# GNN + quantised FFN layer: the wait that lets the FFN integer buffers be rewritten, and the low half of the attention output

A Trainium2 kernel in raw Bass, reviewed for correctness before it was run.

## The reference

~~~python
import numpy as np
import jax
import jax.numpy as jnp
def _softmax(x, axis=-1):
    return jax.nn.softmax(x, axis=axis)
def _gelu(x):
    return jax.nn.gelu(x, approximate=True)
def _silu(x):
    return jax.nn.silu(x)
def _sigmoid(x):
    return jax.nn.sigmoid(x)
def _layernorm(x, axis=-1, eps=1e-05):
    m = jnp.mean(x, axis=axis, keepdims=True)
    v = jnp.var(x, axis=axis, keepdims=True)
    return (x - m) / jnp.sqrt(v + eps)
def _scatter_add(tgt, idx, src, axis=0):
    return tgt.at[idx].add(src)
def _segment_sum(src, seg, n):
    return jax.ops.segment_sum(src, seg, n)
kernel_name = 'mk_gnn_ffn_d1_gnn_r8_fc57de'
def setup_inputs(seed: int=0):
    np.random.seed(seed)
    _w = jnp.asarray
    def _rec_inputs():
        import jax
        import jax.numpy as jnp
        _gk = jax.random.key(seed)
        x = -0.0005963 + 1.001 * jax.random.normal(jax.random.fold_in(_gk, 1), (384, 1024), jnp.float32)
        _s = jax.random.randint(jax.random.fold_in(_gk, 2), (3072,), 0, 384, jnp.int32)
        _d = jax.random.randint(jax.random.fold_in(_gk, 3), (3072,), 0, 384, jnp.int32)
        _loop = jnp.arange(384, dtype=jnp.int32)
        src = jnp.concatenate([_s, _d, _loop])
        dst = jnp.concatenate([_d, _s, _loop])
        _o = jnp.argsort(dst, stable=True)
        src = src[_o]
        dst = dst[_o]
        edge_type_5 = jax.random.randint(jax.random.fold_in(_gk, 12), (6528,), 0, 5, jnp.int32)
        return (x, src, dst, edge_type_5)
    x, src, dst, edge_type_5 = _rec_inputs()
    def _L0_gnn_setup():
        import jax, jax.numpy as jnp
        import numpy as np
        N = 384
        E = 12288
        IN_F = 1024
        OUT_F = 1024
        H = 16
        D = OUT_F // H
        NUM_ETYPES = 4
        def _build_mask(edge_index, edge_type, edge_type_weights, dtype):
            src, dst = (edge_index[0], edge_index[1])
            w = jax.nn.softplus(edge_type_weights)
            mask = jnp.full((N, N), -jnp.inf, dtype=dtype)
            mask = mask.at[src, dst].set(w[edge_type - 1])
            diag = jnp.diagonal(mask)
            idx = jnp.arange(N)
            mask = mask.at[idx, idx].set(jnp.where(jnp.isneginf(diag), w[3], diag))
            return mask
        key = jax.random.key(seed)
        ks = jax.random.split(key, 20)
        p = lambda k, shape: jax.random.normal(k, shape, dtype=jnp.float32) * 0.02
        return {'x': jax.random.normal(ks[0], (N, IN_F), dtype=jnp.float32), 'edge_index': jax.random.randint(ks[1], (2, E), 0, N), 'edge_type': jax.random.randint(ks[2], (E,), 1, NUM_ETYPES + 1), 'edge_type_weights': jnp.ones((NUM_ETYPES,), jnp.float32) + 0.1 * jax.random.normal(ks[3], (NUM_ETYPES,), dtype=jnp.float32), 'wq': p(ks[4], (OUT_F, IN_F)), 'bq': p(ks[5], (OUT_F,)), 'wk': p(ks[6], (OUT_F, IN_F)), 'bk': p(ks[7], (OUT_F,)), 'wv': p(ks[8], (OUT_F, IN_F)), 'bv': p(ks[9], (OUT_F,)), 'wiq': p(ks[10], (OUT_F, OUT_F)), 'biq': p(ks[11], (OUT_F,)), 'wik': p(ks[12], (OUT_F, OUT_F)), 'bik': p(ks[13], (OUT_F,)), 'wiv': p(ks[14], (OUT_F, OUT_F)), 'biv': p(ks[15], (OUT_F,)), 'wo': p(ks[16], (OUT_F, OUT_F)), 'bo': p(ks[17], (OUT_F,))}
    _L0_gnn_all = _L0_gnn_setup()
    _L0_gnn_in = {k: v for k, v in _L0_gnn_all.items() if k in ('edge_type_weights', 'wq', 'bq', 'wk', 'bk', 'wv', 'bv', 'wiq', 'biq', 'wik', 'bik', 'wiv', 'biv', 'wo', 'bo')}
    del _L0_gnn_all
    def _L0_ffn_setup():
        import jax, jax.numpy as jnp
        import numpy as np
        QMAX = 127.0
        def _ste_round(v):
            return v + jax.lax.stop_gradient(jnp.round(v) - v)
        def _act_fake_quant(x, clip_factor):
            scale = jax.nn.sigmoid(clip_factor) * jnp.max(jnp.abs(x)) / QMAX
            return jnp.clip(_ste_round(x / scale), -QMAX - 1.0, QMAX) * scale
        def _weight_fake_quant(w):
            scale = jnp.max(jnp.abs(w), axis=1, keepdims=True) / QMAX
            return jnp.clip(_ste_round(w / scale), -QMAX - 1.0, QMAX) * scale
        key = jax.random.key(seed)
        k1, k2, k3, k4 = jax.random.split(key, 4)
        B, S, H, I = (8, 1024, 1024, 352)
        return {'x': jax.random.normal(k1, (B, S, H), dtype=jnp.float32), 'clip_x': jnp.full((1,), 4.0, dtype=jnp.float32), 'clip_down': jnp.full((1,), 4.0, dtype=jnp.float32), 'w_gate': jax.random.normal(k2, (I, H), dtype=jnp.float32) * 0.02, 'w_up': jax.random.normal(k3, (I, H), dtype=jnp.float32) * 0.02, 'w_down': jax.random.normal(k4, (H, I), dtype=jnp.float32) * 0.02}
    _L0_ffn_all = _L0_ffn_setup()
    _L0_ffn_in = {k: v for k, v in _L0_ffn_all.items() if k in ('clip_x', 'clip_down', 'w_gate', 'w_up', 'w_down')}
    del _L0_ffn_all
    return {'x': x, 'src': src, 'dst': dst, 'edge_type_5': edge_type_5, 'L0_gnn_edge_type_weights': _L0_gnn_in['edge_type_weights'], 'L0_gnn_wq': _L0_gnn_in['wq'], 'L0_gnn_bq': _L0_gnn_in['bq'], 'L0_gnn_wk': _L0_gnn_in['wk'], 'L0_gnn_bk': _L0_gnn_in['bk'], 'L0_gnn_wv': _L0_gnn_in['wv'], 'L0_gnn_bv': _L0_gnn_in['bv'], 'L0_gnn_wiq': _L0_gnn_in['wiq'], 'L0_gnn_biq': _L0_gnn_in['biq'], 'L0_gnn_wik': _L0_gnn_in['wik'], 'L0_gnn_bik': _L0_gnn_in['bik'], 'L0_gnn_wiv': _L0_gnn_in['wiv'], 'L0_gnn_biv': _L0_gnn_in['biv'], 'L0_gnn_wo': _L0_gnn_in['wo'], 'L0_gnn_bo': _L0_gnn_in['bo'], 'L0_ffn_clip_x': _L0_ffn_in['clip_x'], 'L0_ffn_clip_down': _L0_ffn_in['clip_down'], 'L0_ffn_w_gate': _L0_ffn_in['w_gate'], 'L0_ffn_w_up': _L0_ffn_in['w_up'], 'L0_ffn_w_down': _L0_ffn_in['w_down']}
def reference(x, src, dst, edge_type_5, L0_gnn_edge_type_weights, L0_gnn_wq, L0_gnn_bq, L0_gnn_wk, L0_gnn_bk, L0_gnn_wv, L0_gnn_bv, L0_gnn_wiq, L0_gnn_biq, L0_gnn_wik, L0_gnn_bik, L0_gnn_wiv, L0_gnn_biv, L0_gnn_wo, L0_gnn_bo, L0_ffn_clip_x, L0_ffn_clip_down, L0_ffn_w_gate, L0_ffn_w_up, L0_ffn_w_down):
    import jax
    import jax.numpy as jnp
    def _L0_gnn_ref(x, edge_index, edge_type, edge_type_weights, wq, bq, wk, bk, wv, bv, wiq, biq, wik, bik, wiv, biv, wo, bo):
        import jax, jax.numpy as jnp
        import numpy as np
        N = 384
        E = 12288
        IN_F = 1024
        OUT_F = 1024
        H = 16
        D = OUT_F // H
        NUM_ETYPES = 4
        def _build_mask(edge_index, edge_type, edge_type_weights, dtype):
            src, dst = (edge_index[0], edge_index[1])
            w = jax.nn.softplus(edge_type_weights)
            mask = jnp.full((N, N), -jnp.inf, dtype=dtype)
            mask = mask.at[src, dst].set(w[edge_type - 1])
            diag = jnp.diagonal(mask)
            idx = jnp.arange(N)
            mask = mask.at[idx, idx].set(jnp.where(jnp.isneginf(diag), w[3], diag))
            return mask
        q = x @ wq.T + bq
        k = x @ wk.T + bk
        v = x @ wv.T + bv
        q2 = (q @ wiq.T + biq).reshape(N, H, D).transpose(1, 0, 2)
        k2 = (k @ wik.T + bik).reshape(N, H, D).transpose(1, 0, 2)
        v2 = (v @ wiv.T + biv).reshape(N, H, D).transpose(1, 0, 2)
        mask = _build_mask(edge_index, edge_type, edge_type_weights, x.dtype)
        scale = 1.0 / np.sqrt(D).astype(np.float32)
        scores = jnp.einsum('hnd,hmd->hnm', q2, k2) * scale + mask[None]
        attn = jax.nn.softmax(scores, axis=-1)
        out = jnp.einsum('hnm,hmd->hnd', attn, v2)
        out = out.transpose(1, 0, 2).reshape(N, OUT_F)
        return out @ wo.T + bo
    def _L0_ffn_ref(x, clip_x, clip_down, w_gate, w_up, w_down):
        import jax, jax.numpy as jnp
        import numpy as np
        QMAX = 127.0
        def _ste_round(v):
            return v + jax.lax.stop_gradient(jnp.round(v) - v)
        def _act_fake_quant(x, clip_factor):
            scale = jax.nn.sigmoid(clip_factor) * jnp.max(jnp.abs(x)) / QMAX
            return jnp.clip(_ste_round(x / scale), -QMAX - 1.0, QMAX) * scale
        def _weight_fake_quant(w):
            scale = jnp.max(jnp.abs(w), axis=1, keepdims=True) / QMAX
            return jnp.clip(_ste_round(w / scale), -QMAX - 1.0, QMAX) * scale
        xq = _act_fake_quant(x, clip_x[0])
        gate = jnp.einsum('bsh,ih->bsi', xq, _weight_fake_quant(w_gate))
        up = jnp.einsum('bsh,ih->bsi', xq, _weight_fake_quant(w_up))
        h = _act_fake_quant(jax.nn.silu(gate) * up, clip_down[0])
        return jnp.einsum('bsi,hi->bsh', h, _weight_fake_quant(w_down))
    edge_index = jnp.stack([src, dst])
    x = x + _L0_gnn_ref(_layernorm(x, axis=-1), edge_index, edge_type_5, L0_gnn_edge_type_weights, L0_gnn_wq, L0_gnn_bq, L0_gnn_wk, L0_gnn_bk, L0_gnn_wv, L0_gnn_bv, L0_gnn_wiq, L0_gnn_biq, L0_gnn_wik, L0_gnn_bik, L0_gnn_wiv, L0_gnn_biv, L0_gnn_wo, L0_gnn_bo)
    x = x + _L0_ffn_ref(_layernorm(x, axis=-1)[None], L0_ffn_clip_x, L0_ffn_clip_down, L0_ffn_w_gate, L0_ffn_w_up, L0_ffn_w_down)[0]
    return x
_drawn_inputs = setup_inputs
def setup_inputs(seed=0):
    import zlib
    import numpy as np
    out = dict(_drawn_inputs(seed))
    spreads = {}
    factors = {'L0_gnn_edge_type_weights': 5.653,
     'L0_gnn_wq': 4.047,
     'L0_gnn_bq': 8.0,
     'L0_gnn_wk': 4.03,
     'L0_gnn_bk': 8.0,
     'L0_gnn_bv': 4.995,
     'L0_gnn_wiq': 4.0,
     'L0_gnn_biq': 8.0,
     'L0_gnn_wik': 4.014,
     'L0_gnn_bik': 8.0,
     'L0_gnn_biv': 3.63}
    for name, (base, spread) in spreads.items():
        noise = np.random.default_rng([zlib.crc32(name.encode()), seed]).standard_normal(out[name].shape)
        drawn = base * np.exp(spread * noise) if base else spread * noise
        out[name] = jnp.asarray(drawn.astype(out[name].dtype))
    for name, factor in factors.items():
        out[name] = (out[name] * factor).astype(out[name].dtype)
    return out
~~~

## The kernel before

This version gave wrong values:

~~~text
output 0 (384, 1024): relative error 4.984e-02 (under 2e-2 is asked for); farthest at (254, 102): -0.18555288016796112 for 0.07829328626394272
~~~

Parts that the change does not touch are left out, as marked.

~~~python
from contextlib import ExitStack
import concourse.bass as bass
from concourse import mybir
F32 = mybir.dt.float32
F32R = mybir.dt.float32r
BF16 = mybir.dt.bfloat16
F16 = mybir.dt.float16
I32 = mybir.dt.int32
ALU = mybir.AluOpType
ACT = mybir.ActivationFunctionType
X_AXIS = mybir.AxisListType.X
P = 128
N = 384
NT = N // P
C = 1024
KT = C // P
PAIRS = 8
D = 64
HC = C // 2
E = 6528
EPS = 7
EC = 8 * EPS
ONE_HOT = (7, 6, 6, 7)
I_F = 352
I_TILES = [(0, P), (P, P), (2 * P, I_F - 2 * P)]
IT = len(I_TILES)
RING = 4
STAGE = 2
CV, CIV, CQ, CK, CPAIR, CO = 0, 8, 16, 24, 32, 48
CHUNKS = 56
AHEAD = 2
MAGIC = 1.5 * 2.0 ** 23
NO_EDGE = -1e30
QMAX = 127.0
LN_EPS = 1e-5
SCALE = 1.0 / D ** 0.5
BIAS_V, BIAS_Q, BIAS_K, BIAS_IQ, BIAS_IK, BIAS_IV = (KT * i for i in range(6))
CODE_LOW = -108
def gnn_ffn(nc, x, weights, biases, bias_o, edge_cols, edge_rows, edge_w, clips,
            w_gate_up, w_down, key_rows, down_scale_row, out):
    with ExitStack() as ctx:
        def sb(name, shape, dt):
            return ctx.enter_context(nc.sbuf_tensor(name, shape, dt))
        def sem(name):
            return ctx.enter_context(nc.semaphore(name))
        X = sb("X", [P, NT, C], F32)
        XT = [sb(f"XT{i}", [P, KT, N], F32R) for i in range(2)]
        AT = [sb(f"AT{i}", [P, KT, N], F32R) for i in range(2)]
        QT = [sb(f"QT{i}", [P, KT, N], F32R) for i in range(2)]
# ... lines 50 to 53 left out
        PT = [[sb(f"PT{h}{i}", [P, NT, N], F32R) for i in range(2)] for h in range(2)]
        QP = [[sb(f"QP{h}{i}", [P, N], F32R) for i in range(2)] for h in range(2)]
        KP = [sb(f"KP{i}", [P, N], F32R) for i in range(2)]
        VP = [sb(f"VP{i}", [P, NT, P], F32R) for i in range(2)]
        guT = sb("guT", [P, KT, 2 * I_F], BF16)
        wdT = sb("wdT", [P, IT, C], BF16)
        ident = sb("ident", [P, P], F32)
        wide = sb("wide", [P, 5 * P], BF16)
        tri = sb("tri", [P, P], BF16)
        iota = sb("iota", [P, N], F16)
        ones = sb("ones", [1, P], F32)
        bias = sb("bias", [P, 6 * KT], F32)
        edges = sb("edges", [P, 3, EC], I32)
        edge_row = sb("edge_row", [EC, 2, P], I32)
# ... lines 68 to 77 left out
        smx = sb("smx", [P, 4, 2 * NT], F32)
        wsc = sb("wsc", [P, 4, 2 * IT], F32)
        kinds = sb("kinds", [P, 4], F32)
        dsc = sb("dsc", [P, 4, KT], F32)
        ds_row = key_row[0:KT, :]
        gmx = sb("gmx", [P, 20], F32)
        PS = ctx.enter_context(nc.psum_tensor("PS", [P, 8, HC], F32))
        PROJ, TPOSE, SCORE, OUT = 0, 2, 4, 6
        ACC = 4
        key_bc = scratch[:, 0:2 * EPS * P].rearrange("p (b e j) -> p b e j", b=2, e=EPS)
        same = scratch[:, 2 * EPS * P:2 * EPS * P + EPS * P // 2].bitcast(BF16).rearrange("p (e j) -> p e j", e=EPS)
        onehot = scratch[:, 0:EPS * N].bitcast(BF16).rearrange("p (e s n) -> p e s n", e=EPS, s=2)
        gu_in = scratch[:, 0:2 * C].rearrange("p (b c) -> p b c", b=2)
        dn_in = scratch[:, 2 * C:2 * C + 2 * I_F].rearrange("p (b c) -> p b c", b=2)
        at = 2 * C + 2 * I_F
        gu_q = scratch[:, at:at + C // 2].bitcast(BF16)
        dn_q = scratch[:, at + C // 2:at + C // 2 + I_F // 2].bitcast(BF16)
        SM = [scratch[:, h * NT * N:(h + 1) * NT * N].rearrange("p (t n) -> p t n", t=NT) for h in range(2)]
        mask = scratch[:, 2 * NT * N:3 * NT * N].rearrange("p (t n) -> p t n", t=NT)
        bo_bc = V2[:, 1, :]
        xqT = scratch[:, 0:KT * N // 2].bitcast(BF16).rearrange("p (k n) -> p k n", k=KT)
        hid = scratch[:, KT * N // 2:KT * N // 2 + IT * N].rearrange("p (i n) -> p i n", i=IT)
        xq = stage[:, :, :].rearrange("p s c -> p (s c)")[:, 0:NT * C // 2].bitcast(BF16).rearrange(
            "p (t c) -> p t c", t=NT)
        ds_bc = stage[:, 0, :]
        down = stage[:, 1, :].rearrange("p (b c) -> p b c", b=2)
        sig = [V2[:, b, 0:N] for b in range(2)]
        hq = V2[:, 2, 0:IT * N // 2].bitcast(BF16).rearrange("p (i n) -> p i n", i=IT)
        iota_i = scratch[:, 3 * C:3 * C + N].bitcast(I32)
        gu_ps = PS[:, 2, :].bitcast(BF16).rearrange("p (k i) -> p k i", k=KT)
        dn_ps = PS[:, 3, :].bitcast(BF16)[:, 0:IT * P].rearrange("p (i o) -> p i o", i=IT)
        def xq_ps(b):
            return PS[:, b, :].bitcast(BF16)[:, 0:2 * N].rearrange("p (k n) -> p k n", k=2)
# ... lines 111 to 139 left out
        ffn_in = [sem(f"ffn_in{i}") for i in range(2)]
        ffn_q = sem("ffn_q")
        ffn_full = sem("ffn_full")
        ffn_evac = sem("ffn_evac")
        s_full = sem("s_full")
        s_seen = sem("s_seen")
# ... lines 146 to 152 left out
        o_high = sem("o_high")
        o_low = sem("o_low")
        soft_in = sem("soft_in")
        ds_turned = sem("ds_turned")
# ... lines 157 to 187 left out
        def _(sp):
            def load(c, slot):
                sp.dma_start(stage[:, slot, :], weights[bass.ds(c, 1), :, :].rearrange("c p n -> p (c n)")
                             ).then_inc(stage_in[slot], 16)
            def load_ffn(i, j):
                slot = j % 2
                sp.wait_ge(ffn_q, 4 * i + (j + 1))
                if j < IT:
                    sp.dma_start(gu_in[:, slot, :], w_gate_up[bass.ds(IT * i + j, 1), :, :].rearrange("s p n -> p (s n)")
                                 ).then_inc(ffn_in[slot], 16)
                sp.dma_start(dn_in[:, slot, :], w_down[bass.ds(4 * i + j, 1), :, :].rearrange("s p n -> p (s n)")
                             ).then_inc(ffn_in[slot], 16)
            for t in (0, 2):
# ... lines 201 to 214 left out
            with sp.Fori(0, 4) as i:
                for j in range(2):
                    sp.wait_ge(key_used, 2 * i + (j + 1))
                    sp.dma_start(key_bc[:, j, :, :],
                                 key_rows[bass.ds((2 * i + j) * EPS, EPS), :].unsqueeze(0).to_broadcast([P, EPS, P])
                                 ).then_inc(key_in[j], 16)
                    sp.wait_ge(w_low, 2 * i + (j + 3))
# ... lines 222 to 241 left out
        def _(pool):
# ... lines 243 to 259 left out
            def low(c, slot):
                pool.wait_ge(w_high, c + 1)
                pool.tensor_tensor(ring[1][:, slot, :], stage[:, slot % STAGE, :],
                                   ring[0][:, slot, :].bitcast(F32), ALU.subtract).then_inc(w_low, 1)
            with pool.Fori(0, 8) as i:
                for j in range(4):
# ... lines 266 to 268 left out
            def pair_v(u):
                pool.wait_ge(vp_high, u + 1)
                pool.tensor_tensor(VP[1][:, :, :], V2[:, :, bass.ds(u * P, P)],
                                   VP[0][:, :, :].bitcast(F32), ALU.subtract).then_inc(vp_low, 1)
            with pool.Fori(0, 3) as i:
                for b in range(2):
# ... lines 275 to 284 left out
        def _(act):
# ... lines 286 to 288 left out
            act.dma_start(edges[:, :, :], edge_cols).then_inc(edges_in, 16)
            act.dma_start(bias[:, :], biases).then_inc(small_in, 16)
            act.dma_start(ew[:, 0, :], edge_w.rearrange("(a n) -> a n", a=1).to_broadcast([P, 4])
                          ).then_inc(small_in, 16)
# ... lines 293 to 310 left out
            chain.step(act.activation(ew[:, 2, :], ew[:, 1, :], ACT.Exp, scale=-1.0))
            act.activation(ew[:, 3, :], ew[:, 2, :], ACT.Ln, bias=1.0).then_inc(soft_in, 1)
            act.activation(clip[:, 1, :], clip[:, 0, :], ACT.Exp, scale=-1.0).then_inc(soft_in, 1)
            def early(dst, chunk0, bias0):
                with act.Fori(0, 2) as i:
                    for j in range(4):
                        high(2 * i + ((chunk0 + AHEAD + j) // 2), 4 * i + (chunk0 + AHEAD + j), (j + AHEAD) % RING)
                        act.wait_ge(w_used, 4 * i + (RING + chunk0 + j + 1))
                        act.activation(dst[0][:, bass.ds(4 * i + j, 1), :].rearrange("p k n -> p (k n)"),
                                       PS[:, PROJ + j % 2, 0:N], ACT.Identity,
                                       bias=bias[:, bass.ds(4 * i + (bias0 + j), 1)]).then_inc(proj_high, 1)
            early(AT, CV, BIAS_V)
            act.wait_ge(bo_added, 1)
            with act.Fori(0, 2) as i:
                for j in range(4):
                    high(2 * i + ((CIV + AHEAD + j) // 2), 4 * i + (CIV + AHEAD + j), (j + AHEAD) % RING)
                    act.wait_ge(ffn_full, 4 * i + (j + 1))
                    if j < IT:
                        i0, iw = I_TILES[j]
                        act.activation(guT[:, :, bass.ds(I_F * i + i0, iw)], gu_ps[:, :, 0:iw], ACT.Copy)
                    for t, (_, iw) in enumerate(I_TILES):
                        ins = act.activation(wdT[0:iw, t, bass.ds(4 * P * i + j * P, P)], dn_ps[0:iw, t, :], ACT.Copy)
                    ins.then_inc(ffn_evac, 1)
                act.wait_ge(w_used, 4 * i + (RING + CIV + 4))
                for m in range(NT):
                    act.activation(V2[:, m, bass.ds(i * HC, HC)], PS[:, ACC + m, :], ACT.Copy).then_inc(acc_free, 1)
            early(QT, CQ, BIAS_Q)
            early(AT, CK, BIAS_K)
            def q_high(t):
                act.wait_ge(w_used, 2 * t + (RING + CPAIR + 1))
                for h in range(2):
                    r = slice(h * D, h * D + D)
                    ins = act.activation(QP[h][0][r, :], PS[r, PROJ, 0:N], ACT.Identity,
                                         bias=bias[r, bass.ds(t + BIAS_IQ, 1)])
                ins.then_inc(proj_high, 1)
            def k_high(t):
                act.wait_ge(w_used, 2 * t + (RING + CPAIR + 2))
                act.activation(KP[0][:, :], PS[:, PROJ + 1, 0:N], ACT.Identity,
                               bias=bias[:, bass.ds(t + BIAS_IK, 1)]).then_inc(proj_high, 1)
            def v_high(u):
                act.wait_ge(o_full, 2 * u + 1)
                act.activation(VP[0][:, :, :], V2[:, :, bass.ds(u * P, P)],
                               ACT.Copy).then_inc(vp_high, 1)
            def exps(p, h):
                act.wait_ge(nb_ready, 2 * p + (h + 1))
                for m in range(NT):
                    ins = act.activation(SM[h][:, m, :], SM[h][:, m, :], ACT.Exp, scale=SCALE,
                                         bias=smx[:, 1, h * NT + m:h * NT + m + 1],
                                         accum_out=smx[:, 2, h * NT + m:h * NT + m + 1])
                ins.then_inc(exp_done, 1)
            def o_take(u, h):
                r = slice(h * D, h * D + D)
                act.wait_ge(o_full, 2 * u + (h + 2))
                act.activation(XT[0][r, bass.ds(u, 1), :].rearrange("p k n -> p (k n)"), PS[r, OUT + h, 0:N],
                               ACT.Identity, bias=bias[r, bass.ds(u + BIAS_IV, 1)]).then_inc(o_high, 1)
            def probs_high(u):
                for h in range(2):
# ... lines 368 to 410 left out
            act.wait_ge(scales_ready, 1)
            for i in range(IT):
                act.wait_ge(gu_full, i + 1)
                iw = I_TILES[i][1]
                act.activation(sig[i % 2][0:iw, :], PS[0:iw, 2 * (i % 2), 0:N], ACT.Exp,
                               scale=wsc[0:iw, 3, i:i + 1]).then_inc(sig_ready, 1)
        @block.tensor
        def _(pe):
# ... lines 419 to 469 left out
            def ffn_turn(i, j):
                pe.wait_ge(ffn_q, 4 * i + (j + 3))
                pe.wait_ge(ffn_evac, 4 * i + (j + 1))
                if j < IT:
                    iw = I_TILES[j][1]
                    for k in range(KT):
                        pe.transpose(gu_ps[:, k, 0:iw], gu_q[0:iw, k * P:(k + 1) * P], wide[0:iw, 2 * P:2 * P + iw])
                for t, (i0, iw) in enumerate(I_TILES):
                    ins = pe.transpose(dn_ps[0:iw, t, :], dn_q[:, i0:i0 + iw], wide[:, 2 * P:3 * P])
                ins.then_inc(ffn_full, 1)
            pe.wait_ge(proj_low, 8 + 2)
            wide_product(CIV, AT, 0, ffn_turn)
            pe.wait_ge(ffn_evac, 8 + 1)
            pe.transpose(PS[0:KT, TPOSE, 0:P], dsc[:, 1, :], ident[:, :]).then_inc(ds_turned, 1)
            pe.wait_ge(acc_free, 3 * NT)
            pe.wait_ge(diag_ready, 1)
# ... lines 486 to 520 left out
            def weigh(u, h):
                pe.wait_ge(vp_low, u + 1)
                pe.wait_ge(t_low, 6 * u + (8 + 3 * h + 3 + 2))
                pe.wait_ge(o_low, 2 * u + (h + 1))
                for m in range(NT):
                    ins = passes(PS[:, OUT + h, 0:N], [VP[s][:, m, :] for s in range(2)],
                                 [PT[h][s][:, m, :] for s in range(2)], m == 0, m == NT - 1)
                ins.then_inc(o_full, 1)
# ... lines 529 to 573 left out
            pair(7, None, None, False, False)
            pe.wait_ge(o_low, 16 + 2)
            wide_product(CO, XT, 2)
            def reduce_max(n, col):
# ... lines 578 to 593 left out
            pe.wait_ge(xqt_evac, KT // 2)
            for i in range(IT):
                if i >= 2:
                    pe.wait_ge(gu_free, i - 1)
# ... lines 598 to 605 left out
            for m in range(NT):
                for hf in range(2):
                    t = 2 * m + hf
                    if t == 0:
                        pe.wait_ge(hq_ready, IT)
                    if t >= 4:
                        pe.wait_ge(d_free, t - 3)
                    for i in range(IT):
                        iw = I_TILES[i][1]
                        ins = pe.matmul(PS[:, 4 + t % 4, :], hq[0:iw, i, m * P:(m + 1) * P],
                                        wdT[0:iw, i, hf * HC:(hf + 1) * HC], start=(i == 0), stop=(i == IT - 1))
                    ins.then_inc(d_full, 1)
        @block.vector
        def _(dve):
            chain = Chain(dve, dve_chain)
            dve.sem_inc(t_low, 2)
            dve.sem_inc(proj_low, 2)
            dve.sem_inc(acc_free, NT)
            dve.sem_inc(key_used, 2)
            dve.sem_inc(ffn_q, 2)
            dve.sem_inc(ffn_evac, 1)
            dve.sem_inc(s_free, 2)
            dve.sem_inc(o_low, 2)
            def norm(n):
                for m in range(NT):
                    v, root, inv, two = (rs[:, c, m:m + 1] for c in range(4))
                    if n == 0:
                        dve.wait_ge(x_in[m], 16)
                    for g in range(2):
                        chain.link(dve.bn_stats(stats[:, m, g, :], X[:, m, g * HC:(g + 1) * HC]))
                    chain.join()
                    chain.step(dve.bn_aggr(mv[:, m, :], stats[:, m, :, :].rearrange("p a b -> p (a b)")))
                    dve.tensor_scalar(v, mv[:, m, 1:2], LN_EPS, None, ALU.add).then_inc(var_ready, 1)
                    dve.wait_ge(root_ready, NT * n + m + 1)
                    chain.step(dve.reciprocal(inv, root))
                    chain.step(dve.scalar_tensor_tensor(two, inv, v, root, ALU.mult, ALU.add))
                    chain.step(dve.tensor_scalar(two, two, 0.5, None, ALU.mult))
                    chain.step(dve.reciprocal(inv, two))
                    dve.tensor_scalar(V2[:, m, :], X[:, m, :], mv[:, m, 0:1], inv,
                                      ALU.subtract, ALU.mult).then_inc(y_ready, 1)
            norm(0)
            dve.wait_ge(edges_in, 2 * 16)
            dve.scalar_tensor_tensor(key_row[:, :], edge_row[:, 0, :], float(N), edge_row[:, 1, :],
                                     ALU.mult, ALU.add).then_inc(keys_made, 1)
            def t_rest(tau, bank, high, low):
                dve.wait_ge(t_high, tau + 1)
                dve.tensor_tensor(low, PS[:, bank, 0:N], high.bitcast(F32), ALU.subtract).then_inc(t_low, 1)
            for k in range(KT):
                t_rest(k, k, XT[0][:, k, :], XT[1][:, k, :])
            SRC, DST, KEY, TYP, NEG, VAL = range(6)
            chain.link(dve.tensor_copy(ecol[:, SRC, :], edges[:, 0, :]))
            chain.link(dve.tensor_copy(ecol[:, DST, :], edges[:, 1, :]))
            chain.step(dve.tensor_scalar(ecol[:, TYP, :], edges[:, 2, :], 4.0, -1.0, ALU.min, ALU.add))
            chain.link(dve.scalar_tensor_tensor(ecol[:, KEY, :], ecol[:, SRC, :], float(N), ecol[:, DST, :],
                                                ALU.mult, ALU.add))
            chain.step(dve.tensor_scalar(ecol[:, NEG, :], ecol[:, TYP, :], 0.0, 4.0, ALU.is_lt, ALU.mult))
            chain.step(dve.tensor_tensor(ecol[:, TYP, :], ecol[:, TYP, :], ecol[:, NEG, :], ALU.add))
            chain.step(dve.tensor_scalar(ecol[:, TYP, :], ecol[:, TYP, :], 0.25, 1.0, ALU.mult, ALU.add))
            dve.wait_ge(consts, 10)
            chain.step(dve.tensor_scalar(code_e[:, :], code_e[:, :], 23, None, ALU.logical_shift_left))
            chain.link(dve.tensor_tensor(ecol[:, VAL, :], ecol[:, TYP, :], code_e[:, :].bitcast(F32), ALU.mult))
            chain.link(dve.tensor_copy(iota[:, :], iota_i))
            chain.link(dve.memset(gmx[:, 16:16 + IT], 0.0))
            dve.tensor_scalar(diag[:, :], ident[:, :], 1.75 * 2.0 ** (CODE_LOW - 4), None,
                              ALU.mult).then_inc(diag_ready, 1)
            for h in range(2):
                r = slice((1 - h) * D, (1 - h) * D + D)
                for s in range(2):
                    chain.link(dve.memset(QP[h][s][r, :].bitcast(F32), 0.0))
            def tile_low(a, k, b, dst, col):
                dve.wait_ge(proj_high, a + 1)
                at_k = [dst[s][:, bass.ds(k, 1), :].rearrange("p k n -> p (k n)") for s in range(2)]
                dve.scalar_tensor_tensor(at_k[1], PS[:, PROJ + b, 0:N], bias[:, bass.ds(col, 1)],
                                         at_k[0].bitcast(F32), ALU.add, ALU.subtract).then_inc(proj_low, 1)
            base = chain.n
            with dve.Fori(0, 2) as i:
                for j in range(4):
                    s = 4 * i + j
                    chain.n = 8 * i + (base + 2 * j)
                    dve.wait_ge(key_in[j % 2], 32 * i + 16 * (j // 2 + 1))
                    cols = bass.ds(s * EPS, EPS)
                    dve.wait_ge(key_used, s + 2)
                    chain.step(dve.tensor_tensor(same[:, :, :], key_bc[:, j % 2, :, :],
                                                 ecol[:, KEY, cols].unsqueeze(2).to_broadcast([P, EPS, P]),
                                                 ALU.is_equal))
                    chain.step(dve.tensor_tensor(same[:, :, :], same[:, :, :],
                                                 tri[:, :].unsqueeze(1).to_broadcast([P, EPS, P]), ALU.mult))
                    dve.tensor_reduce(dup[:, cols], same[:, :, :], X_AXIS, ALU.max).then_inc(key_used, 1)
                    tile_low(4 * i + j, s, j % 2, AT, s + BIAS_V)
            chain.n = base + 16
            dve.wait_ge(key_used, 8 + 2)
            chain.step(dve.tensor_scalar(dup[:, :], dup[:, :], -1.0, 1.0, ALU.mult, ALU.add))
            chain.step(dve.tensor_tensor(ecol[:, VAL, :], ecol[:, VAL, :], dup[:, :], ALU.mult))
            dve.wait_ge(bc_in, 16)
            for m in range(NT):
                ins = dve.tensor_tensor(X[:, m, :], X[:, m, :], bo_bc, ALU.add)
            ins.then_inc(bo_added, 1)
            def to_ints(src, q, sc, col, turned):
                chain.step(dve.tensor_reduce(sc[:, 0, col], src, X_AXIS, ALU.max, apply_absolute_value=True))
                chain.step(dve.tensor_scalar(sc[:, 1, col], sc[:, 0, col], 1.0 / QMAX, None, ALU.mult))
                chain.step(dve.reciprocal(sc[:, 2, col], sc[:, 1, col]))
                chain.step(dve.tensor_scalar(src, src, sc[:, 2, col], MAGIC, ALU.mult, ALU.add))
                dve.wait_ge(ffn_full, turned)
                return dve.tensor_scalar(q, src, MAGIC, None, ALU.subtract)
            base = chain.n
            with dve.Fori(0, 2) as i:
                for j in range(4):
                    chain.n = 28 * i + (base + 8 * j)
                    dve.wait_ge(ffn_in[j % 2], [64 * i + 32, 48 * i + 32, 64 * i + 64, 48 * i + 48][j])
                    if j < IT:
                        to_ints(gu_in[:, j % 2, :], gu_q, wsc, bass.ds(IT * i + j, 1), 4 * i + j)
                    to_ints(dn_in[:, j % 2, :], dn_q, dsc, bass.ds(4 * i + j, 1), 4 * i + j).then_inc(ffn_q, 1)
            chain.n = base + 56
            dve.wait_ge(ds_turned, 1)
            dve.tensor_copy(ds_row[:, :], PS[0:KT, TPOSE, 0:P]).then_inc(ds_made, 1)
            dve.wait_ge(ffn_full, 8)
            with dve.Fori(0, 2) as i:
                for j in range(4):
                    before = sum(ONE_HOT) * i + (sum(ONE_HOT[:j]) - ONE_HOT[j - 1])
                    for s in range(ONE_HOT[j]):
                        e = sum(ONE_HOT) * i + (sum(ONE_HOT[:j]) + s)
                        dve.wait_ge(oh_used, before + (s + 1 + EPS))
                        dve.tensor_scalar(onehot[:, s, 0, :], iota[:, :], ecol[:, SRC, bass.ds(e, 1)],
                                          ecol[:, VAL, bass.ds(e, 1)], ALU.is_equal, ALU.mult)
                        dve.tensor_scalar(onehot[:, s, 1, :], iota[:, :], ecol[:, DST, bass.ds(e, 1)],
                                          None, ALU.is_equal).then_inc(oh_ready, 1)
                    tile_low(4 * i + (8 + j), 4 * i + j, j % 2, QT, 4 * i + (BIAS_Q + j))
            dve.wait_ge(soft_in, 2)
            chain.step(dve.scalar_tensor_tensor(ew[:, 4, :], ew[:, 0, :], 0.0, ew[:, 3, :], ALU.max, ALU.add))
            chain.step(dve.tensor_scalar(ew[:, 5, :], ew[:, 4, :], 1.0 / SCALE, None, ALU.mult))
            chain.step(dve.tensor_scalar(clip[:, 2, :], clip[:, 1, :], 1.0, None, ALU.add))
            chain.step(dve.reciprocal(clip[:, 3, :], clip[:, 2, :]))
            chain.step(dve.tensor_scalar(clip[:, 2, :], clip[:, 3, :], 1.0 / QMAX, None, ALU.mult))
            code = PS[:, ACC:ACC + NT, 0:N]
            dve.wait_ge(code_full, 1)
            kind = SM[0].bitcast(I32)
            chain.step(dve.tensor_scalar(kind, code.bitcast(I32), 21, 3, ALU.logical_shift_right, ALU.bitwise_and))
            chain.step(dve.tensor_scalar(mask, code, 0.0, NO_EDGE, ALU.is_equal, ALU.mult))
            base = chain.n
            with dve.Fori(0, 4) as w:
                chain.n = 2 * w + base
                tile_low(2 * w + 16, 2 * w, 0, AT, 2 * w + BIAS_K)
                chain.step(dve.tensor_scalar(SM[1], kind, kinds[:, bass.ds(w, 1)], ew[:, 5, bass.ds(w, 1)],
                                             ALU.is_equal, ALU.mult))
                tile_low(2 * w + 17, 2 * w + 1, 1, AT, 2 * w + (BIAS_K + 1))
                chain.step(dve.tensor_tensor(mask, mask, SM[1], ALU.add))
            chain.n = base + 8
            def q_low(t):
                dve.wait_ge(proj_high, 2 * t + 25)
                for h in range(2):
                    r = slice(h * D, h * D + D)
                    ins = dve.scalar_tensor_tensor(QP[h][1][r, :], PS[r, PROJ, 0:N], bias[r, bass.ds(t + BIAS_IQ, 1)],
                                                   QP[h][0][r, :].bitcast(F32), ALU.add, ALU.subtract)
                ins.then_inc(proj_low, 1)
            def k_low(t):
                dve.wait_ge(proj_high, 2 * t + 26)
                dve.scalar_tensor_tensor(KP[1][:, :], PS[:, PROJ + 1, 0:N], bias[:, bass.ds(t + BIAS_IK, 1)],
                                         KP[0][:, :].bitcast(F32), ALU.add, ALU.subtract).then_inc(proj_low, 1)
            def masked(p, m):
                for h in range(2):
                    dve.wait_ge(s_full, 6 * p + (2 * m + h + 1))
                    dve.sem_inc(s_seen, 1)
                    dve.tensor_tensor_reduce(SM[h][:, m, :], PS[:, SCORE + h, 0:N], mask[:, m, :], 1.0, -3e38,
                                             ALU.add, ALU.max, smx[:, 0, h * NT + m:h * NT + m + 1]
                                             ).then_inc(s_free, 1)
            def negate(p):
                dve.wait_ge(s_free, 6 * p + (6 + 2))
                for h in range(2):
                    hs = slice(h * NT, (h + 1) * NT)
                    dve.tensor_scalar(smx[:, 1, hs], smx[:, 0, hs], -SCALE, None, ALU.mult).then_inc(nb_ready, 1)
            def normalise(p, h):
                hs = slice(h * NT, (h + 1) * NT)
                dve.wait_ge(exp_done, 2 * p + (h + 1))
                chain.step(dve.reciprocal(smx[:, 3, hs], smx[:, 2, hs]))
                for m in range(NT):
                    ins = dve.tensor_scalar(SM[h][:, m, :], SM[h][:, m, :], smx[:, 3, h * NT + m:h * NT + m + 1],
                                            None, ALU.mult)
                ins.then_inc(p_ready, 1)
            def o_rest(u, h):
                r = slice(h * D, h * D + D)
                at_u = [XT[s][r, bass.ds(u, 1), :].rearrange("p k n -> p (k n)") for s in range(2)]
                dve.wait_ge(o_high, 2 * u + (h + 1))
                dve.tensor_tensor(at_u[1], PS[r, OUT + h, 0:N], at_u[0].bitcast(F32), ALU.subtract
                                  ).then_inc(o_low, 1)
            q_low(0)
            k_low(0)
            masked(0, 0)
            masked(0, 1)
            masked(0, 2)
            negate(0)
            q_low(1)
            normalise(0, 0)
            normalise(0, 1)
            k_low(1)
            def pair(u, scores=True, proj=True):
                for h in range(2):
                    for m in range(NT):
                        t_rest(6 * u + (8 + 3 * h + m), TPOSE + (h * NT + m) % 2, PT[h][0][:, m, :], PT[h][1][:, m, :])
                if scores:
                    masked(u + 1, 0)
                    masked(u + 1, 1)
                    masked(u + 1, 2)
                    negate(u + 1)
                o_rest(u, 0)
                if proj:
                    q_low(u + 2)
                if scores:
                    normalise(u + 1, 0)
                    normalise(u + 1, 1)
                o_rest(u, 1)
                if proj:
                    k_low(u + 2)
            base = chain.n
            with dve.Fori(0, 3) as i:
                for b in range(2):
                    chain.n = 4 * i + (base + 2 * b)
                    pair(2 * i + b)
            chain.n = base + 12
            pair(6, True, False)
            pair(7, False, False)
            with dve.Fori(0, 2) as i:
                dve.wait_ge(w_used, 4 * i + (RING + CO + 4))
                for m in range(NT):
                    dve.tensor_tensor(X[:, m, bass.ds(i * HC, HC)], PS[:, ACC + m, :],
                                      X[:, m, bass.ds(i * HC, HC)], ALU.add).then_inc(acc_free, 1)
            dve.wait_ge(acc_free, 5 * NT)
            norm(1)
            dve.wait_ge(y_ready, 2 * NT)
            def greatest(n, cols, col):
                chain.join()
                dve.tensor_reduce(gmx[0:cols.shape[0], col:col + 1], cols, X_AXIS, ALU.max).then_inc(red_t, 1)
                dve.wait_ge(red_b, 2 * n + 1)
                dve.tensor_reduce(gmx[0:1, 8:9], PS[0:1, TPOSE, 0:cols.shape[0]], X_AXIS, ALU.max).then_inc(red_m, 1)
                dve.wait_ge(red_b, 2 * n + 2)
                chain.step(dve.tensor_tensor(gmx[:, 9 + n:10 + n], PS[:, TPOSE + 1, 0:1], clip[:, 2, n:n + 1], ALU.mult))
                chain.step(dve.reciprocal(gmx[:, 11 + n:12 + n], gmx[:, 9 + n:10 + n]))
            for m in range(NT):
                chain.link(dve.tensor_reduce(gmx[:, 1 + m:2 + m], V2[:, m, :], X_AXIS, ALU.max,
                                             apply_absolute_value=True))
            greatest(0, gmx[:, 1:4], 0)
            def quantise(src, dst, col):
                chain.step(dve.tensor_scalar(src, src, gmx[:src.shape[0], col:col + 1], QMAX, ALU.mult, ALU.min))
                chain.step(dve.tensor_scalar(src, src, -QMAX - 1.0, MAGIC, ALU.max, ALU.add))
                return dve.tensor_scalar(dst, src, MAGIC, None, ALU.subtract)
            for hf in range(2):
                for m in range(NT):
                    quantise(V2[:, m, hf * HC:(hf + 1) * HC], xq[:, m, hf * HC:(hf + 1) * HC], 11
                             ).then_inc(xq_ready, 1)
            chain.step(dve.tensor_scalar(wsc[:, 2, :], wsc[:, 1, :], gmx[:, 9:10], None, ALU.mult))
            dve.tensor_scalar(wsc[:, 3, :], wsc[:, 2, :], -1.0, None, ALU.mult).then_inc(scales_ready, 1)
            for i in range(IT):
                iw = I_TILES[i][1]
                g, u = PS[0:iw, 2 * (i % 2), 0:N], PS[0:iw, 2 * (i % 2) + 1, 0:N]
                ht = hid[0:iw, i, :]
                sg = sig[i % 2][0:iw, :]
                dve.wait_ge(sig_ready, i + 1)
                chain.step(dve.tensor_scalar(sg, sg, 1.0, None, ALU.add))
                chain.step(dve.reciprocal(sg, sg))
                chain.step(dve.scalar_tensor_tensor(ht, g, wsc[0:iw, 2, i:i + 1], sg, ALU.mult, ALU.mult))
                dve.scalar_tensor_tensor(ht, u, wsc[0:iw, 2, IT + i:IT + i + 1], ht, ALU.mult, ALU.mult
                                         ).then_inc(gu_free, 1)
                dve.wait_ge(gu_free, i + 1)
                chain.link(dve.tensor_reduce(gmx[0:iw, 16 + i:17 + i], ht, X_AXIS, ALU.max, apply_absolute_value=True))
            chain.join()
            greatest(1, gmx[:, 16:16 + IT], 4)
            for i, (_, iw) in enumerate(I_TILES):
                quantise(hid[0:iw, i, :], hq[0:iw, i, :], 12).then_inc(hq_ready, 1)
            dve.wait_ge(dsbc_in, 16)
            for m in range(NT):
                for hf in range(2):
                    t = 2 * m + hf
                    cs = slice(hf * HC, (hf + 1) * HC)
                    dve.wait_ge(d_full, t + 1)
                    if t >= 2:
                        dve.wait_ge(y_out, t - 1)
                    dve.scalar_tensor_tensor(down[:, hf, :], PS[:, 4 + t % 4, :], gmx[:, 10:11],
                                             ds_bc[:, cs], ALU.mult, ALU.mult).then_inc(d_free, 1)
                    dve.wait_ge(d_free, t + 1)
                    dve.tensor_tensor(X[:, m, cs], X[:, m, cs], down[:, hf, :], ALU.add).then_inc(y_out, 1)
NAMES = ["x", "weights", "biases", "bias_o", "edge_cols", "edge_rows", "edge_w", "clips",
         "w_gate_up", "w_down"]
def layout(x, src, dst, edge_type_5, L0_gnn_edge_type_weights, L0_gnn_wq, L0_gnn_bq, L0_gnn_wk, L0_gnn_bk,
# ... lines 888 to 897 left out
    biases = np.concatenate([np.asarray(b).reshape(KT, P) for b in
                             (L0_gnn_bv, L0_gnn_bq, L0_gnn_bk, L0_gnn_biq, L0_gnn_bik, L0_gnn_biv)]).T
    ones = np.ones((IT * P - I_F, C), np.float32)
    edge = [np.concatenate([np.asarray(a, np.int32), np.full(EC * P - E, f, np.int32)]).reshape(EC, P)
            for a, f in ((src, -1), (dst, -1), (edge_type_5, 1))]
    return {
# ... lines 904 to 909 left out
        "w_gate_up": np.concatenate([np.asarray(L0_ffn_w_gate), ones, np.asarray(L0_ffn_w_up), ones]
                                    ).reshape(2 * IT, P, C),
        "w_down": np.asarray(L0_ffn_w_down).reshape(KT, P, I_F),
    }
def kernel(**inputs):
# ... lines 915 to 919 left out
    args = [nc.dram_tensor(f"in_{n}", arrays[f"in_{n}"].shape, mybir.dt.from_np(arrays[f"in_{n}"].dtype),
                           kind="ExternalInput").ap() for n in NAMES]
    key_rows = nc.dram_tensor("key_rows", (EC, P), F32, kind="Internal").ap()
    down_scale_row = nc.dram_tensor("down_scale_row", (C,), F32, kind="Internal").ap()
    out = nc.dram_tensor("out", (N, C), F32, kind="ExternalOutput").ap()
# ... lines 925 to 928 left out
~~~

## The change

The kernel keeps float32 accuracy by splitting each operand into an F32R high half and an F32R remainder. The remainder of the attention output is now taken against `PS + biv`, the same quantity that ScalarE rounds into `XT[0]`, so the two halves sum to the biased output. In the weight quantisation that runs beside the V product, VectorE now rewrites `gu_q` and `dn_q` only after the previous chunk has been turned by TensorE and copied out of PSUM by ScalarE.

~~~diff
--- before.py
+++ after.py
@@ -704,18 +704,18 @@
                 chain.step(dve.tensor_reduce(sc[:, 0, col], src, X_AXIS, ALU.max, apply_absolute_value=True))
                 chain.step(dve.tensor_scalar(sc[:, 1, col], sc[:, 0, col], 1.0 / QMAX, None, ALU.mult))
                 chain.step(dve.reciprocal(sc[:, 2, col], sc[:, 1, col]))
                 chain.step(dve.tensor_scalar(src, src, sc[:, 2, col], MAGIC, ALU.mult, ALU.add))
-                dve.wait_ge(ffn_full, turned)
+                dve.wait_ge(ffn_evac, turned)
                 return dve.tensor_scalar(q, src, MAGIC, None, ALU.subtract)
             base = chain.n
             with dve.Fori(0, 2) as i:
                 for j in range(4):
                     chain.n = 28 * i + (base + 8 * j)
                     dve.wait_ge(ffn_in[j % 2], [64 * i + 32, 48 * i + 32, 64 * i + 64, 48 * i + 48][j])
                     if j < IT:
-                        to_ints(gu_in[:, j % 2, :], gu_q, wsc, bass.ds(IT * i + j, 1), 4 * i + j)
-                    to_ints(dn_in[:, j % 2, :], dn_q, dsc, bass.ds(4 * i + j, 1), 4 * i + j).then_inc(ffn_q, 1)
+                        to_ints(gu_in[:, j % 2, :], gu_q, wsc, bass.ds(IT * i + j, 1), 4 * i + (j + 1))
+                    to_ints(dn_in[:, j % 2, :], dn_q, dsc, bass.ds(4 * i + j, 1), 4 * i + (j + 1)).then_inc(ffn_q, 1)
             chain.n = base + 56
             dve.wait_ge(ds_turned, 1)
             dve.tensor_copy(ds_row[:, :], PS[0:KT, TPOSE, 0:P]).then_inc(ds_made, 1)
             dve.wait_ge(ffn_full, 8)
@@ -784,10 +784,10 @@
             def o_rest(u, h):
                 r = slice(h * D, h * D + D)
                 at_u = [XT[s][r, bass.ds(u, 1), :].rearrange("p k n -> p (k n)") for s in range(2)]
                 dve.wait_ge(o_high, 2 * u + (h + 1))
-                dve.tensor_tensor(at_u[1], PS[r, OUT + h, 0:N], at_u[0].bitcast(F32), ALU.subtract
-                                  ).then_inc(o_low, 1)
+                dve.scalar_tensor_tensor(at_u[1], PS[r, OUT + h, 0:N], bias[r, bass.ds(u + BIAS_IV, 1)],
+                                         at_u[0].bitcast(F32), ALU.add, ALU.subtract).then_inc(o_low, 1)
             q_low(0)
             k_low(0)
             masked(0, 0)
             masked(0, 1)
~~~

## The check

The check is the build for the chip, then a run in the instruction-level simulator with its race detector on. The run must end, and the outputs must be finite and agree with the reference within bounds. The ways it can end:

A. it passes
B. a data race: two accesses to the same memory (SBUF, PSUM or DRAM) that nothing orders, a PSUM bank conflict among them
C. a semaphore race: a wait that different increments can meet, or an increment or clear that is not ordered with a wait and can change what the wait sees
D. deadlock or hang: instructions wait on each other for ever, whether the build finds the cycle, the simulator stops, or the run times out
E. NaN or inf turns up in an output or on the way
F. wrong values: finite, but they differ from the reference by more than the check allows
G. a read of memory that was never written or still holds another tile's data, or an access out of bounds
H. the build refuses the kernel: no space, an operand or instruction that the hardware rules do not allow, or a check of the builder such as low-precision accumulation
I. the chip stops the program with an error

## The review, before the run

**Attention output, `o_take` / `o_rest`.** ScalarE writes `XT[0] = r(PS + biv)` through `ACT.Identity` with `bias[r, u + BIAS_IV]`. The old remainder was `PS - XT[0]`, so high plus low gave `PS` and `biv` vanished before the `wo` product. The new form `(PS + bias) - XT[0]` restores it.

The operand order of `scalar_tensor_tensor` (in0, scalar, in1, op0, op1) matches `q_low`, `k_low` and `tile_low`, which have the same shape. The column agrees with `o_take`. V2 gets no bias earlier, so `biv` is not counted twice, and softmax rows sum to one.

**Legality of the new instruction.** There is one PSUM tensor, one SBUF tensor and one pointer scalar. The Trainium skill's PSUM page allows one PSUM tensor input and does not count pointer scalars. All operands start at partition 0 or 64 together. The F32R output matches `q_low`.

**Ordering of `o_rest`.** `dve.wait_ge(o_high, 2 * u + (h + 1))` still precedes it and `o_low` still follows. `bias` has been read by VectorE since the first `tile_low`, behind ScalarE's `proj_high`.

**`gu_q`, `dn_q` reuse.** Let g = 4i + j. VectorE writes chunk g after `ffn_evac >= g + 1`. One of those counts is `dve.sem_inc(ffn_evac, 1)`, so g evacuations have happened. Evacuation g-1 comes after ScalarE's `ffn_full >= g`, whose increment sits on the last transpose of chunk g-1. TensorE has therefore finished reading both buffers, and the order runs TensorE → ScalarE → VectorE.

**Can two increments meet the new wait?** Evacuation g needs `ffn_full` g+1, which needs `ffn_q` g+3, which VectorE raises after both of its waits for chunk g. The count there is at most g+1. At g = 0 only VectorE's own increment can meet it. TensorE already waits for the same values in `ffn_turn`.

**Deadlock.** The chain is now VectorE g → turn g → evacuation g → VectorE g+1, which is serial but acyclic.
- Evacuation g-1 sits behind `high(9+g)` on ScalarE. That needs an earlier ring chunk used by TensorE and stage chunk 9+g loaded by SP.
- `load_ffn` for chunk x waits `ffn_q >= x + 1`, so only chunks through x-2 must be converted.
- A cycle would need `load_ffn(g+2)` queued before the load of chunk 9+g. The key loop's `w_low >= 2i+j+3` and ScalarE's need for chunk 9 before its last V activation imply that chunks through at least 9 are queued before this phase. The remaining SP loop is not shown, but natural orders leave slack.
- The last trip reaches g = 7, a wait for 8. TensorE's later `ffn_evac >= 8 + 1` matches 1 + 8.

**Other counts.** Neither edit adds a `chain` step, so `28 * i + (base + 8 * j)` and `base + 56` still hold. `ffn_in` waits (32/64 and 32/48 per pass) match the loads.

**Later aliases.** `mask` covers `gu_q` and `dn_q`. The retained `dve.wait_ge(ffn_full, 8)` precedes it.

**PSUM banks 2 and 3.** TensorE still waits for evacuation before rewriting them.

**Numerics.** `biv` has std 0.0726. Through `wo` (0.02, 1024 terms) its loss is about 0.0465 against an output rms near 1.03, or 4.5e-2, close to the reported 4.98e-2. The LayerNorm refinement, the rounding by `MAGIC`, both clip scales, the type-0-to-3 mapping and the per-column down scales agree with the reference.

**Least trust.** The failing element was off by 0.264, more than the roughly 0.16 expected for the largest of 1024 such column errors. A second, smaller value fault cannot be excluded. None shows in the visible lines, and the missing bias is of the right size. The hidden SP order comes second.

A 0.85, B 0.02, C 0.02, D 0.03, E 0.005, F 0.06, G 0.005, H 0.01, I 0.00

Forecast: A

## The result

The version passed the check.

## Why

Two edits landed together, and the pass covers both. The version before them ran to the end and gave wrong values, 4.984e-02 against 2e-2.

**High and low halves of the attention output.** ScalarE's `o_take` rounds `PS + biv` into `XT[0]`, using `bias[r, bass.ds(u + BIAS_IV, 1)]`. The old remainder was `PS` minus `XT[0]`, so the halves summed to `PS` and `biv` never reached the `wo` product. The new `scalar_tensor_tensor` computes `(PS + bias) - XT[0]` with `ALU.add, ALU.subtract` and the same bias column, so the halves sum to `PS + biv`. Softmax rows sum to one, so adding `biv` after the weighting equals the reference.

By the draws, `biv` has a spread of about 0.073. Through `wo` its loss is about 0.046 against an output near 1. That alone exceeds the bound and is close to the reported error. A wrong column, such as `BIAS_IK`, would again leave halves that do not add up to `PS + biv`.

**PSUM and SBUF order around `o_rest`.** `dve.wait_ge(o_high, 2 * u + (h + 1))` places it after ScalarE's read and write. The one increment of `o_low` moved to the new instruction. With two seeded, `weigh` waits for 2u + h + 1, which is the remainder of pair u-1, head h. `pe.wait_ge(o_low, 16 + 2)` still counts eight pairs of two.

**Rewriting `gu_q` and `dn_q`.** Number the chunks g = 4i + j. VectorE now waits for `ffn_evac` at g + 1. One count is seeded, so chunk g-1 has been evacuated. ScalarE evacuated it only after `act.wait_ge(ffn_full, 4 * i + (j + 1))`, and that increment sits on the last transpose. TensorE has therefore read both buffers.

The changed argument `4 * i + (j + 1)` matters here. With `4 * i + j` on `ffn_evac`, the seed would stand in for one evacuation, and VectorE could overwrite chunk g-1 while TensorE still transposes it.

One more count would hang the kernel. VectorE's wait stands before its `then_inc(ffn_q, 1)`. For chunk 0 it would wait for ScalarE's evacuation, which waits for TensorE's turn, which waits for `ffn_q` at 3, the increment VectorE has not made. Neither slip was run.

**Which increment meets the wait.** Evacuation g needs `ffn_full` at g + 1, which needs `ffn_q` at g + 3. VectorE raises that only after its waits for chunk g, so a later evacuation cannot meet them early.

**Counts left alone.** No `chain` step was added, so `28 * i + (base + 8 * j)` and `base + 56` still fit.

**What is not settled.** The edits were not run apart. By the visible lines the old `dve.wait_ge(ffn_full, turned)` with 4i + j also waited for the transposes of chunk g-1, so nothing shown says the new wait was needed. The lost bias predicts a largest column error near 0.16, while element (254, 102) was off by 0.264. What made up the rest is not shown, and the passing run gives no error figure.

## On a chip

The pass shows the ordering and values in the simulator; no chip run is shown, so the F32R rounding behind the two halves and the ScalarE tables (the skill's activation page gives `exp` a 400-ULP budget) remain unmeasured for this kernel. The new instruction reads one PSUM tensor, one SBUF tensor and a pointer scalar, a form the skill's PSUM page allows.

## The review in hindsight

The review forecast A and was right. The deciding step was the algebra: "high plus low gave `PS` and `biv` vanished before the `wo` product", followed by an estimate of 4.5e-2 against the reported 4.98e-2. The second was to count the seeded `sem_inc(ffn_evac, 1)` into the wait for g + 1 and follow it back to the last transpose.

It also set its own explanation against the worst element, found 0.264 where about 0.16 was expected, and kept 0.06 for wrong values. That doubt was fair and the pass does not explain the gap, though for the inputs checked it rules out a remaining error above the bound.

One point could have been sharper. The review did not say that the old wait on `ffn_full` at g already kept the transposes of chunk g-1 ahead of the rewrite. Saying so would have separated the edit the values needed from the one that, by the visible lines, only tightens the order.

## What to carry to other kernels

When a value is split into a rounded half and a remainder, check that the remainder is taken against exactly the quantity that was rounded, bias included; otherwise the sum of the halves quietly drops the difference. Estimate the size of the dropped term and compare it with the reported error, the worst element as well as the norm. When a wait moves from one semaphore to another, recount its threshold with the new semaphore's seeded increments, because the same number can then admit one step too many or never be reached.
